# A change to a kernel

A Trainium2 kernel in raw Bass. Each change is traced through the code before it is run; then its result is given, and at the end why.

## The inputs

From the reference program:

~~~python
kernel_name = 'mk_decoder_postln_d1_seqx_r4_f8de18'
~~~

The reference program's inputs, by name, type and shape:

~~~text
x: float32 [8, 256, 256]
ctx_1024: float32 [8, 256, 256]
L0_attn_qkv_w: float32 [256, 768]
L0_attn_c1: float32 []
L0_attn_c2: float32 []
L0_attn_conv1_w: float32 [4, 1, 3]
L0_attn_gn_g: float32 [4]
L0_attn_gn_b: float32 [4]
L0_attn_conv2_w: float32 [1, 4, 3]
L0_attn_conv2_b: float32 [1]
L0_attn_ch_w1: float32 [256, 64]
L0_attn_ch_b1: float32 [64]
L0_attn_ch_w2: float32 [64, 256]
L0_attn_ch_b2: float32 [256]
L0_attn_proj_w: float32 [256, 256]
L0_attn_proj_b: float32 [256]
L0_xattn_Wq: float32 [256, 256]
L0_xattn_Wk: float32 [256, 256]
L0_xattn_Wv: float32 [256, 256]
L0_xattn_Wo: float32 [256, 256]
L0_xattn_W1: float32 [256, 256]
L0_xattn_b1: float32 [256]
L0_xattn_W2: float32 [256, 256]
L0_xattn_b2: float32 [256]
L0_xattn_ln1_g: float32 [256]
L0_xattn_ln1_b: float32 [256]
L0_xattn_ln2_g: float32 [256]
L0_xattn_ln2_b: float32 [256]
L0_ffn_in_proj_w: float32 [768, 256]
L0_ffn_in_proj_b: float32 [768]
L0_ffn_out_proj_w: float32 [256, 256]
L0_ffn_out_proj_b: float32 [256]
L0_ffn_ln1_g: float32 [256]
L0_ffn_ln1_b: float32 [256]
L0_ffn_ln2_g: float32 [256]
L0_ffn_ln2_b: float32 [256]
L0_ffn_w_group: float32 [256, 4]
L0_ffn_b_group: float32 [4]
L0_ffn_w_expert: float32 [4, 256, 2]
L0_ffn_b_expert: float32 [4, 2]
L0_ffn_w1: float32 [8, 256, 512]
L0_ffn_b1: float32 [8, 512]
L0_ffn_w2: float32 [8, 512, 256]
L0_ffn_b2: float32 [8, 256]
~~~

## The kernel

This version passes the check below. Parts that the changes do not touch are left out, as marked.

~~~python
from contextlib import ExitStack
import concourse.bass as bass
from concourse import mybir
# ... lines 4 to 9 stand in the diff
P = 128
B, S, D = 8, 256, 256
T = S // P
C = D // P
NT = B * T
H, HD = 16, 16
HC = H // C
G, EPG = 4, 2
E = G * EPG
F = 512
FC = F // P
CH4 = 4
R = D // 4
EPS = 1e-5
PAIRS = B // 2
TILES = NT + E - 1
ROW = 2 * D
# ... lines 27 to 32 left out
MM = ALU.mult
AD = ALU.add
SU = ALU.subtract
def build(nc, I, out):
# ... lines 37 to 41 left out
    vT_d = scratch("vT_d", (B, P, C * S))
    xc_d = scratch("xc_d", (B * S, ROW))
    outer = ExitStack()
    with outer:
        def sbo(name, shape, dt=F32):
            return outer.enter_context(nc.sbuf_tensor(name, shape, dt))
        ident = sbo("ident", [P, P])
        logit = sbo("logit", [P, NT, 12])
        stat = sbo("stat", [P, NT, 5])
        wtok = sbo("wtok", [P, T, B])
        xsum = sbo("xsum", [P, C, B])
        chan = sbo("chan", [P, C, B])
        nhalf = sbo("nhalf", [P, NT])
        bank = [outer.enter_context(nc.psum_tensor(f"bank{i}", [P, 512], F32)) for i in range(4)]
# ... lines 56 to 59 left out
        w1 = sbo("w1", [P, E, C, F])
        b2 = sbo("b2", [P, E, D])
# ... lines 62 to 78 left out
        gate_stage(nc, I, sem, ident, nhalf, stat, xsum, chan, wtok, dw, ahead, pT, pD, pS, vT_d)
        next_stage()
        attention_stage(nc, I, sem, ident, nhalf, chan, wtok, logit, dw, w1, b2, ahead, pT, pD, pW,
# ... lines 82 to 84 left out
        moe_stage(nc, I, sem, ident, nhalf, logit, w1, b2, bank, xc_d, out)
        next_stage()
def halves(t):
    return t[:, :, :].rearrange("p a b -> p (a b)")
def plain(pe, out, left, right, start=True, stop=True):
    n = len(left)
    last = None
    for c in range(n):
        last = pe.matmul(out, left[c], right[c], start=(start and c == 0), stop=(stop and c == n - 1))
    return last
def product(pe, out, left, right, start=True, stop=True):
    n = len(left)
    last = None
# ... lines 98 to 101 left out
        last = pe.matmul(out, ll, rh, start=False, stop=(stop and c == n - 1))
    return last
class Chain:
    def __init__(self, eng, semaphore, per=0, i=0, base=0):
        self.eng, self.sem, self.per, self.i, self.base, self.n = eng, semaphore, per, i, base, 0
    def __call__(self, ins):
        self.n += 1
        ins.then_inc(self.sem, 1)
        self.eng.wait_ge(self.sem, self.i * self.per + self.base + self.n)
def gate_stage(nc, I, sem, ident, nhalf, stat, xsum, chan, wtok, dw, ahead, pT, pD, pS, vT_d):
    with ExitStack() as ctx:
        def sb(name, shape, dt=F32):
            return ctx.enter_context(nc.sbuf_tensor("g_" + name, shape, dt))
# ... lines 115 to 124 left out
        tick = sb("tick", [P, 1])
        prod = sb("prod", [P, T, D])
        c12 = sb("c12", [P, 2])
        gw = {n: sb(n, s) for n, s in dict(c1w=[32, 3], c2w=[32, 3], gg=[32, 1], gb=[32, 1], cb=[8, 1],
                                           w1=[P, C, R], b1=[R, 1], w2=[R, D], b2=[P, C]).items()}
# ... lines 130 to 144 left out
        def sems(names):
            return (sem("g_" + n) for n in names.split())
        w_in, small_in, w_hi, w_lo, mask0, masks = sems("w_in small_in w_hi w_lo mask0 masks")
# ... lines 148 to 150 left out
        x_in, x_tr, x_hi, x_lo = lane("x_in"), lane("x_tr"), lane("x_hi"), lane("x_lo")
# ... lines 152 to 154 left out
        arep_ok, a_tr, st_ok, gm_mm, dev_ok, gv_mm, var_ok, rstd_ok, y_ok, y_mm = sems(
# ... lines 156 to 158 left out
        pX = pS[2:4]
# ... lines 160 to 162 left out
        def _(sp):
            sp.dma_start(w[:, :, :], I["qkv"].rearrange("(c p) n -> p c n", p=P)).then_inc(w_in, 16)
            with sp.Fori(0, PAIRS) as i:
                for l in range(2):
                    sp.wait_ge(x_tr[l], i + 1)
                    sp.dma_start(x[l][:, :, :], I["x"][bass.ds(2 * i + l, 1), :, :].rearrange(
                        "b (t p) d -> p (b t) d", p=P)).then_inc(x_in[l], 16)
            sp.dma_start(c12[:, :], I["c12"].partition_broadcast(P)).then_inc(small_in, 16)
            for n in ("c1w", "c2w", "gg", "gb", "cb", "b1", "w2", "b2"):
                sp.dma_start(gw[n][:, :], I["g_" + n]).then_inc(small_in, 16)
            sp.dma_start(gw["w1"][:, :, :], I["g_w1"].rearrange("(c p) n -> p c n", p=P)).then_inc(small_in, 16)
            for n in ORDER:
                if n not in (W_O, W_OB):
                    sp.dma_start(dw[:, n, :, :], I["wall"][n].rearrange("(c p) n -> p c n", p=P)).then_inc(dw_in, 16)
# ... lines 177 to 183 left out
            for l in range(2):
                sp.dma_start(ahead["cin"][l][:, :, :], I["ctx"][l].rearrange("(t p) d -> p t d", p=P)).then_inc(ahead_in, 16)
                sp.dma_start(ahead["x"][l][:, :, :], I["x"][l].rearrange("(t p) d -> p t d", p=P)).then_inc(ahead_in, 16)
            sp.dma_start(ahead["pos"][:, :, :], I["pe"].rearrange("(t p) d -> p t d", p=P)).then_inc(ahead_in, 16)
            sp.dma_start(ahead["rows"][:, :, :], I["rows"][0:11].rearrange("r d -> (r d)").partition_broadcast(P)
                         ).then_inc(ahead_in, 16)
            sp.dma_start(ahead["bfeat"][:, :, :], I["bfeat"]).then_inc(ahead_in, 16)
            sp.dma_start(chunk[:, :], I["chunk"]).then_inc(chunk_in, 16)
            sp.dma_start(ahead["part"][:, :], I["part"]).then_inc(ahead_in, 16)
            sp.dma_start(ahead["brow"][:, :], I["br"].partition_broadcast(P)).then_inc(ahead_in, 16)
            sp.dma_start(ahead["wr"][:, :, :], I["wr"].rearrange("(c p) n -> p c n", p=P)).then_inc(ahead_in, 16)
# ... lines 195 to 198 left out
        def _(pool):
# ... lines 200 to 205 left out
            pool.affine_select(out=ident[:, :], in_=ident[:, :], compare_op=ALU.not_equal, fill=1.0, base=0,
                               pattern=[[-1, P]], channel_multiplier=1).then_inc(masks, 1)
            pm = pairm[:, :].rearrange("p (g c) -> p g c", c=2)
            pool.affine_select(out=pm, in_=pm, compare_op=ALU.is_ge, fill=0.0, base=0,
                               pattern=[[-2, 16], [0, 2]], channel_multiplier=1).then_inc(masks, 1)
            for m in (selb, selq):
                pool.affine_select(out=m[:, :], in_=m[:, :], compare_op=ALU.is_ge, fill=0.0, base=0,
                                   pattern=[[-CH4, B]], channel_multiplier=1).then_inc(masks, 1)
            pool.wait_ge(masks, 4)
            pool.affine_select(out=pm, in_=pm, compare_op=ALU.is_ge, fill=0.0, base=1,
                               pattern=[[2, 16], [0, 2]], channel_multiplier=-1).then_inc(masks, 1)
            for m in (selb, selq):
                pool.affine_select(out=m[:, :], in_=m[:, :], compare_op=ALU.is_ge, fill=0.0, base=CH4 - 1,
                                   pattern=[[CH4, B]], channel_multiplier=-1).then_inc(masks, 1)
# ... lines 220 to 222 left out
        def _(pe):
# ... lines 224 to 290 left out
        def _(act):
# ... lines 292 to 324 left out
        def _(dve):
# ... lines 326 to 395 left out
            step(dve.tensor_scalar(hid0[:, :], pS[2][0:R, 0:B], 1.0 / S, gw["b1"][:, 0:1], MM, AD))
# ... lines 397 to 399 left out
            w1, w2 = gw["c1w"], gw["c2w"]
# ... lines 401 to 425 left out
                last = dve.tensor_scalar(ze[0][:, c, :], pS[3][:, c * B:(c + 1) * B], gw["b2"][:, c:c + 1], None, AD)
# ... lines 427 to 496 left out
def attention_stage(nc, I, sem, ident, nhalf, chan, wtok, logit, dw, w1, b2, ahead, pT, pD, pW,
                    vT_d, xc_d):
    with ExitStack() as ctx:
        def sb(name, shape, dt=F32):
            return ctx.enter_context(nc.sbuf_tensor("a_" + name, shape, dt))
        def both(name, shape, dt=F32):
            return [sb(f"{name}{l}", shape, dt) for l in range(2)]
        cin, x, pos, rows, brow, bfeat, chunk_r, part, wr = (
# ... lines 505 to 517 left out
        var, rstd = both("var", [P, T]), both("rstd", [P, T])
        tick = sb("tick", [P, 1])
        def one(name):
            return sem("a_" + name)
# ... lines 522 to 531 left out
        rs_ok = lane("rs_ok", 5)
# ... lines 533 to 585 left out
        def _(sp):
# ... lines 587 to 665 left out
        def _(pool):
            opened(pool, cin_ok, xb_ok, rs_ok, q_ok, x1b_ok, x2b_ok, x4b_ok, x4f_ok)
            ones = Chain(pool, ones_ok)
# ... lines 669 to 722 left out
        def _(pe):
# ... lines 724 to 732 left out
            def warm(bank, n):
                for _ in range(n):
                    pe.matmul(bank[:, 0:S], ident[:, :], dw[:, W_K, 0, :], start=True, stop=True)
# ... lines 736 to 740 left out
            def bias(n, bank):
# ... lines 742 to 937 left out
        def _(act):
# ... lines 939 to 974 left out
            def first(i, l, n):
                if n == 1:
# ... lines 977 to 981 left out
                    for c in range(C):
                        last_ = act.activation(thv[l][:, c, :], vT[l][:, c, :], ACT.Copy,
                                               scale=chan[:, c, 2 * i + l:2 * i + l + 1])
# ... lines 985 to 1000 left out
            def middle(i, l, n):
# ... lines 1002 to 1009 left out
                elif n == 10:
                    act.wait_ge(mm_w1[l].s, mm_w1[l].at(i, 0))
                    act.activation(halves(th[l]), pD[l][:, :], ACT.Relu).then_inc(hi_r[l].s, 1)
# ... lines 1013 to 1031 left out
        def _(dve):
# ... lines 1033 to 1068 left out
            def scaled(i, l, k, y, done, bias=None, out=None):
                dve.wait_ge(rs_ok[l].s, rs_ok[l].at(i, k))
# ... lines 1071 to 1081 left out
            def attention(i, l, a, beside):
                beside(0)
                for r in range(ROUNDS):
                    jj, t = divmod(r, T)
                    dve.wait_ge(s1.s, s1.at(i, number(l, a) + r))
                    dve.tensor_reduce(nmax[l][:, t, :].rearrange("p (h c q e) -> p h q c e", h=HALVES, c=C, q=2)[
                                          :, jj // 2, jj % 2, :, :],
                                      pW[r % 2][:, :].rearrange("p (c e s) -> p c e s", c=C, e=2),
                                      AX.X, ALU.max, negate=True).then_inc(mx.s, 1)
# ... lines 1091 to 1098 left out
            def maxima_lo(i, l, a, h):
                dve.wait_ge(mx_hi[l].s, mx_hi[l].at(i, 2 * a + h))
                dve.tensor_tensor(mrow[:, h, 1, :], pT[l][0:HC, h * S:(h + 1) * S],
                                  mrow[:, h, 0, :].bitcast(F32), SU).then_inc(mx_lo[l].s, 1)
# ... lines 1103 to 1137 left out
            def middle(i, l, n):
# ... lines 1139 to 1142 left out
                elif n == 5:
                    scaled(i, l, 1, x2, ln1, bias=R_XB1)
# ... lines 1145 to 1158 left out
                elif n == 26:
                    dve.wait_ge(mm_v[l].s, mm_v[l].at(i, 1))
                    dve.tensor_tensor(va[l][:, :, :, 0:HD],
                                      pD[l][:, :].rearrange("p (t h d) -> p t h d", t=T, h=H),
                                      rows[:, R_BV, :].rearrange("p (h d) -> p h d", h=H).unsqueeze(1
                                          ).to_broadcast([P, T, H, HD]), AD).then_inc(va_b[l].s, 1)
            def last(i, l, n):
                if n == 4:
                    dve.wait_ge(mm_o[l].s, mm_o[l].at(i, 1))
                    normed(i, l, pD, R_FG1, cen_o, 1)
                elif n == 5:
                    scaled(i, l, 4, x2, ln1, bias=R_FB1)
                elif n == 9:
                    dve.wait_ge(mm_r[l].s, mm_r[l].at(i, 0))
                    dve.tensor_tensor(logit[:, (2 * i + l) * T:(2 * i + l + 1) * T, :],
                                      pD[l][:, 0:T * 12].rearrange("p (t n) -> p t n", t=T),
                                      brow[:, :].unsqueeze(1).to_broadcast([P, T, 12]), AD).then_inc(lg_ok[l].s, 1)
            walk(dve, AT_DVE, attention, own, tail, first, middle, last)
XB, UB = 11, 4
AHEAD = 8
def moe_stage(nc, I, sem, ident, nhalf, logit, w1, b2, bank, xc_d, out):
    with ExitStack() as ctx:
        def sb(name, shape, dt=F32):
            return ctx.enter_context(nc.sbuf_tensor("m_" + name, shape, dt))
# ... lines 1183 to 1235 stand in the diff
            if c >= 0:
# ... lines 1237 to 1304 stand in the diff
                    done(pe, xT_ok, c)
                    for k in range(C):
                        last = pe.transpose(pX[l][:, k * P:(k + 1) * P], xs[(c + 2) % XB][:, k * P:(k + 1) * P], ident[:, :])
# ... lines 1308 to 1336 stand in the diff
            act.wait_ge(g_in, 1)
# ... lines 1338 to 1470 stand in the diff
                done(dve, z_ok, c - 2)
                dve.tensor_tensor(y[c % 2][:, :], pY[c % 2][:, 0:D], b2[:, bass.ds(e, 1), :].rearrange("p o f -> p (o f)"), AD
                                  ).then_inc(y_ok, 1)
            def first_b(c):
                done(dve, y_ok, c)
                done(dve, c_ok, c - 2)
                dve.scalar_tensor_tensor(z[c % 2][:, :], y[c % 2][:, :], gates[:, c:c + 1], xs[c % XB][:, 0:D],
                                         MM, AD).then_inc(z_ok, 1)
            def first_c(c):
                done(dve, z_ok, c)
                dve.bn_stats(bn1[c % 2][:, :], z[c % 2][:, :]).then_inc(s1_ok, 1)
            def first_d(c):
                done(dve, s1_ok, c)
# ... lines 1484 to 1497 stand in the diff
                dve.bn_stats(bn2[c % 2][:, :], u[c % UB][:, :]).then_inc(s2_ok, 1)
            def second_c(c):
                done(dve, s2_ok, c)
# ... lines 1501 to 1514 stand in the diff
                if there(c - 3):
                    shift(c - 3)
                if there(c - 1):
                    first_a(c - 1)
                if there(c - 2):
                    second_c(c - 2)
                if there(c - 1):
                    first_b(c - 1)
                if there(c - 2):
                    second_d(c - 2)
                if there(c - 1):
                    first_c(c - 1)
                    first_d(c - 1)
                    first_e(c - 1)
def layouts(inputs):
    import numpy as np
# ... lines 1531 to 1534 left out
    a["g_c1w"] = np.tile(g["L0_attn_conv1_w"].reshape(CH4, 3), (B, 1))
    a["g_c2w"] = np.tile(g["L0_attn_conv2_w"].reshape(CH4, 3), (B, 1))
    a["g_gg"] = np.tile(g["L0_attn_gn_g"].reshape(CH4, 1), (B, 1))
    a["g_gb"] = np.tile(g["L0_attn_gn_b"].reshape(CH4, 1), (B, 1))
    a["g_cb"] = np.tile(g["L0_attn_conv2_b"].reshape(1, 1), (B, 1))
# ... lines 1540 to 1551 left out
    a["wr"] = np.concatenate([f_("w_group"), f_("w_expert").transpose(1, 0, 2).reshape(D, E)], 1)
    a["br"] = np.concatenate([f_("b_group"), f_("b_expert").reshape(E)])
    a["bfeat"] = np.stack([x_("b1"), by_head(bi[0:D]), by_head(bi[D:2 * D])], 1).reshape(C, P, 3).transpose(0, 2, 1)
    a["bfeat"] = np.concatenate([a["bfeat"]] * 2)
    a["chunk"] = np.tile(np.repeat(np.eye(C, dtype=np.float32), S, axis=1), (2, 1))
    a["part"] = np.repeat(np.eye(2, dtype=np.float32), C, axis=0)
    a["rows"] = np.stack([g["L0_attn_proj_b"], x_("b2"), bi[2 * D:], f_("out_proj_b"), x_("ln1_g"), x_("ln1_b"),
                          x_("ln2_g"), x_("ln2_b"), f_("ln1_g"), f_("ln1_b"), f_("ln2_b"), f_("ln2_g")])
    a["w1"], a["b1"], a["w2"], a["b2"] = f_("w1"), f_("b1"), f_("w2"), f_("b2")
    a["cst"] = np.concatenate([P * np.arange(NT), np.arange(TILES)]).astype(np.float32)
    pos = np.arange(S, dtype=np.float32)[:, None]
# ... lines 1563 to 1568 left out
def kernel(**inputs):
# ... lines 1570 to 1572 left out
    arrays, I = {}, {}
    for name, a in layouts(inputs).items():
        arrays[f"in_{name}_dram"] = a
        I[name] = nc.dram_tensor(f"in_{name}_dram", a.shape, mybir.dt.from_np(a.dtype), kind="ExternalInput").ap()
# ... lines 1577 to 1580 left out
~~~

## The check

Each version is built for the chip and then run in the instruction-level simulator with its race detector on. The run must end, and the outputs must be finite and agree with the reference within bounds. A version can fail by a data race, a semaphore race, a deadlock, NaN or inf, wrong values, a read of memory that it has not written, or a refusal by the build. The simulator fills memory that was never written with NaN and refuses most reads of bytes that still belong to an earlier tile.

## Change 1, to the kernel above

~~~diff
--- before.py
+++ after.py
@@ -4,6 +4,7 @@
 F32 = mybir.dt.float32
 F32R = mybir.dt.float32r
 I32 = mybir.dt.int32
+BF16 = mybir.dt.bfloat16
 ALU = mybir.AluOpType
 ACT = mybir.ActivationFunctionType
 AX = mybir.AxisListType
@@ -1183,53 +1184,65 @@
         def some(n, name, shape, dt=F32):
             return [sb(f"{name}{l}", shape, dt) for l in range(n)]
         w2 = sb("w2", [P, E, FC, D])
-        b1 = sb("b1", [P, E, F])
-        past = sb("past", [P, NT, TILES + 1])
-        want = sb("want", [P, NT, 3, TILES])
-        place = sb("place", [P, NT, P])
-        line = sb("line", [P, P])
-        gate = sb("gate", [P, NT])
-        gates = sb("gates", [P, TILES])
-        free = sb("free", [P, TILES])
+        b1r = sb("b1r", [E * FC, P])
+        b1T = sb("b1T", [P, E, FC])
         gain = sb("gain", [P, D])
         cst = sb("cst", [P, NT + TILES])
-        low, ones = sb("low", [P, P]), sb("ones", [P, P])
-        gl, gx, gp, raw, ohg = (sb(n, [P, NT, G]) for n in "gl gx gp raw ohg".split())
-        el, ee, ep, pick = (sb(n, [P, NT, G, EPG]) for n in "el ee ep pick".split())
-        esel, ohe = sb("esel", [P, NT, EPG]), sb("ohe", [P, NT, EPG])
-        r16 = some(6, "r", [P, NT])
-        em, es = sb("em", [P, NT, G]), sb("es", [P, NT, G])
-        oh = sb("oh", [P, NT, E])
-        cum = some(2, "cum", [P, NT, E])
-        rank = sb("rank", [P, NT, E])
+        ones, nup = sb("ones", [P, P], BF16), sb("nup", [P, P], BF16)
+        weight = sb("weight", [P, E])
+        keep = sb("keep", [P, E, NT])
+        one9 = sb("one9", [P, E + 1])
+        floor = sb("floor", [P, TILES])
+        line, pnum = sb("line", [P, P]), sb("pnum", [P, 2])
+        gmax, emax = sb("gmax", [P, NT]), sb("emax", [P, NT, G])
+        raw, rawe = sb("raw", [P, NT, G]), sb("rawe", [P, NT, E])
+        key, key2, kmax = sb("key", [P, NT, E]), sb("key2", [P, NT, E]), sb("kmax", [P, NT])
+        oh = sb("oh", [P, NT, E], BF16)
+        cum, rank, rank2 = sb("cum", [P, E, NT]), sb("rank", [P, E, NT]), sb("rank2", [P, E, NT])
         cmp_n = sb("cmp_n", [P, E, NT])
-        ntile = some(4, "ntile", [P, E])
-        start = sb("start", [P, E])
-        cmp_t = sb("cmp_t", [P, TILES, E])
-        texp = sb("texp", [P, TILES])
-        texp_i = sb("texp_i", [P, TILES], I32)
-        after, token = sb("after", [P, 1]), sb("token", [P, NT])
+        ntile, edge = sb("ntile", [P, E + 1]), sb("edge", [P, E + 1])
+        pos, tile1, slot = sb("pos", [P, NT]), sb("tile1", [P, NT]), sb("slot", [P, NT])
+        past = sb("past", [P, NT, TILES + 1])
+        want = sb("want", [P, NT, 3, TILES], BF16)
+        place = sb("place", [P, NT, P], BF16)
+        cmp_t, texp, texp_i = sb("cmp_t", [P, TILES, E]), sb("texp", [P, TILES]), sb("texp_i", [P, TILES], I32)
         ids, oids = sb("ids", [P, TILES], I32), sb("oids", [P, TILES], I32)
+        idn, idf = sb("idn", [P, TILES]), sb("idf", [P, TILES])
+        free = sb("free", [P, TILES])
+        gl, gx, gs = sb("gl", [P, NT, G]), sb("gx", [P, NT, G]), sb("gs", [P, NT])
+        el, ee, es = sb("el", [P, NT, G, EPG]), sb("ee", [P, NT, G, EPG]), sb("es", [P, NT, G])
+        esel, et, gate = sb("esel", [P, NT, E]), some(2, "et", [P, NT]), sb("gate", [P, NT])
+        wantg = sb("wantg", [P, NT, TILES])
+        place32 = sb("place32", [P, NT, P])
+        gates = sb("gates", [P, TILES])
         xs = some(XB, "xs", [P, ROW])
-        xT, hb, hT = some(2, "xT", [P, C, P]), some(2, "hb", [P, F]), some(2, "hT", [P, FC, P])
+        xT, hT = some(2, "xT", [P, C, P]), some(2, "hT", [P, FC, P])
+        w1t = some(2, "w1t", [P, C, F])
         y, z, u, o = some(2, "y", [P, D]), some(2, "z", [P, D]), some(UB, "u", [P, D]), some(2, "o", [P, D])
         bn1, bn2 = some(2, "bn1", [P, 6]), some(2, "bn2", [P, 6])
         mv1, mv2 = some(2, "mv1", [P, 2]), some(UB, "mv2", [P, 2])
-        var1, var2 = some(2, "var1", [P, 1]), some(UB, "var2", [P, 1])
-        rstd1, rstd2, mr = some(2, "rstd1", [P, 1]), some(UB, "rstd2", [P, 1]), some(UB, "mr", [P, 1])
-        tick = sb("tick", [P, 1])
+        var, rstd, mr = some(UB, "var", [P, 2]), some(UB, "rstd", [P, 2]), some(UB, "mr", [P, 1])
         def one(name):
             return sem("m_" + name)
-        w_in, b_in, c_in, m0, masks, cst_in = (one(n) for n in "w_in b_in c_in m0 masks cst_in".split())
-        g_in, g_ex, e_in, e_ex, oh_ok, cnt_mm, line_mm, want_ok, place_ok, id_mm, id_ok, oid_ok, tab_ok, rch = (
-            one(n) for n in "g_in g_ex e_in e_ex oh_ok cnt_mm line_mm want_ok place_ok id_mm id_ok oid_ok tab_ok rch".split())
+        w_in, b_in, c_in, cst_in, m0, weight_ok, masks, keep_ok = (
+            one(n) for n in "w_in b_in c_in cst_in m0 weight_ok masks keep_ok".split())
+        gmax_ok, emax_ok, raw_ok, rawe_ok, key_ok, key2_ok, kmax_ok, oh_ok = (
+            one(n) for n in "gmax_ok emax_ok raw_ok rawe_ok key_ok key2_ok kmax_ok oh_ok".split())
+        g_in, g_ex, e_in, e_ex, gs_ok, es_ok, line_mm, cnt_mm, b1_tr, b1_ok = (
+            one(n) for n in "g_in g_ex e_in e_ex gs_ok es_ok line_mm cnt_mm b1_tr b1_ok".split())
+        cum_ok, cmp_ok, rank_ok, ntile_ok, edge_ok, rank2_ok, pos_ok, past_ok, tile_ok, slot_ok = (
+            one(n) for n in "cum_ok cmp_ok rank_ok ntile_ok edge_ok rank2_ok pos_ok past_ok tile_ok slot_ok".split())
+        pnum_ok, floor_ok, line_ok, want_ok, wantp_ok, wantn_ok, place_ok, place32_ok = (
+            one(n) for n in "pnum_ok floor_ok line_ok want_ok wantp_ok wantn_ok place_ok place32_ok".split())
+        id_mm, idn_ok, id_ok, oid_ok, tab_ok, gate_ok, wantg_ok, gate_mm, gates_ok, tch, gch = (
+            one(n) for n in "id_mm idn_ok id_ok oid_ok tab_ok gate_ok wantg_ok gate_mm gates_ok tch gch".split())
         xs_in = [one(f"xs_in{b}") for b in range(XB)]
         out_w = [one(f"out_w{l}") for l in range(2)]
-        x_tr, h_mm, h_tr, y_mm, xT_ok, hb_ok, hT_ok, o_ok, rs1_ok, rs2_ok = (
-            one(n) for n in "x_tr h_mm h_tr y_mm xT_ok hb_ok hT_ok o_ok rs1_ok rs2_ok".split())
+        x_tr, h_mm, y_mm, xT_ok, w1_ok, hT_ok, o_ok, rs_ok = (
+            one(n) for n in "x_tr h_mm y_mm xT_ok w1_ok hT_ok o_ok rs_ok".split())
         y_ok, z_ok, s1_ok, a1_ok, c_ok, var1_ok, u_ok, s2_ok, a2_ok, var2_ok, mr_ok = (
             one(n) for n in "y_ok z_ok s1_ok a1_ok c_ok var1_ok u_ok s2_ok a2_ok var2_ok mr_ok".split())
-        pX, pH, pHT, pY = bank[0:2], bank[2:4], bank[4:6], bank[6:8]
+        pX, pH, pG, pY = bank[0:2], bank[2:4], bank[4:6], bank[6:8]
         def there(c):
             return 0 <= c < TILES
         def done(eng, semaphore, c):
@@ -1237,68 +1250,97 @@
                 eng.wait_ge(semaphore, c + 1)
         def expert(eng, c):
             return eng.value_load(texp_i[0:1, c:c + 1], min_val=0, max_val=E - 1)
+        def flat(t):
+            return t[:, :, :].rearrange("p a b -> p (a b)")
         block = ctx.enter_context(nc.Block())
         @block.sync
         def _(sp):
             sp.dma_start(cst[:, :], I["cst"].partition_broadcast(P)).then_inc(cst_in, 16)
-            sp.dma_start(b1[:, :, :], I["b1"].partition_broadcast(P)).then_inc(b_in, 16)
-            sp.dma_start(w2[:, :, :, :], I["w2"].rearrange("e (c p) f -> p e c f", p=P)).then_inc(w_in, 16)
+            sp.dma_start(b1r[:, :], I["b1"].rearrange("e (m p) -> (e m) p", p=P)).then_inc(b_in, 16)
+            for e in range(E):
+                sp.dma_start(w2[:, e, :, :], I["w2"][e].rearrange("(c p) f -> p c f", p=P)).then_inc(w_in, 16)
             for l in range(2):
                 sp.wait_ge(out_w[l], 16 * ((TILES + 1 - l) // 2))
         @block.gpsimd
         def _(pool):
-            pool.memset(low[:, :], 1.0).then_inc(m0, 1)
+            for e in range(E):
+                last = pool.memset(weight[:, e:e + 1], float(E - e))
+            last.then_inc(weight_ok, 1)
             pool.memset(ones[:, :], 1.0).then_inc(m0, 1)
-            pool.wait_ge(m0, 2)
-            pool.affine_select(out=low[:, :], in_=low[:, :], compare_op=ALU.is_ge, fill=0.0, base=-1,
-                               pattern=[[1, P]], channel_multiplier=-1).then_inc(masks, 1)
+            pool.memset(nup[:, :], -1.0).then_inc(m0, 1)
+            pool.memset(keep[:, :, :], 1.0).then_inc(m0, 1)
+            pool.memset(one9[:, :], 1.0).then_inc(m0, 1)
+            pool.memset(ntile[:, 0:1], 0.0).then_inc(m0, 1)
+            pool.memset(past[:, :, TILES:TILES + 1], 0.0).then_inc(m0, 1)
+            pool.wait_ge(m0, 6)
+            pool.affine_select(out=nup[:, :], in_=nup[:, :], compare_op=ALU.is_ge, fill=0.0, base=0,
+                               pattern=[[-1, P]], channel_multiplier=1).then_inc(masks, 1)
+            pool.memset(keep[:, :, 0:1], 0.0).then_inc(keep_ok, 1)
             def gather(c):
                 done(pool, u_ok, c - XB)
                 pool.indirect_dma_start(out=xs[c % XB][:, :], out_offset=None, in_=xc_d,
                                         in_offset=bass.IndirectOffsetOnAxis(ap=ids[:, c:c + 1], axis=0)
                                         ).then_inc(xs_in[c % XB], 16)
+            def powers(c):
+                a, b = (0 if there(c) else 1), (2 if there(c - 1) else 1)
+                if there(c):
+                    done(pool, var1_ok, c)
+                if there(c - 1):
+                    done(pool, var2_ok, c - 1)
+                done(pool, o_ok, c - 1 - UB)
+                pool.tensor_tensor(rstd[c % UB][:, a:b], var[c % UB][:, a:b], nhalf[:, a:b], ALU.pow).then_inc(rs_ok, 1)
             pool.wait_ge(id_ok, 1)
             for c in range(AHEAD):
                 gather(c)
             flat_out = out.rearrange("b s d -> (b s) d")
-            for c in range(TILES + 4):
+            for c in range(TILES + 2):
                 if there(c + AHEAD):
                     gather(c + AHEAD)
-                if there(c):
-                    done(pool, var1_ok, c)
-                    pool.tensor_tensor(rstd1[c % 2][:, :], var1[c % 2][:, :], nhalf[:, 0:1], ALU.pow).then_inc(rs1_ok, 1)
-                if there(c - 1):
-                    done(pool, var2_ok, c - 1)
-                    done(pool, o_ok, c - 1 - UB)
-                    pool.tensor_tensor(rstd2[(c - 1) % UB][:, :], var2[(c - 1) % UB][:, :], nhalf[:, 0:1], ALU.pow
-                                       ).then_inc(rs2_ok, 1)
-                if there(c - 3):
-                    if c == 3:
+                if c <= TILES:
+                    powers(c)
+                if there(c - 2):
+                    if c == 2:
                         pool.wait_ge(oid_ok, 1)
-                    done(pool, o_ok, c - 3)
+                    done(pool, o_ok, c - 2)
                     pool.indirect_dma_start(out=flat_out, out_offset=bass.IndirectOffsetOnAxis(
-                                                ap=oids[:, c - 3:c - 2], axis=0),
-                                            in_=o[(c - 3) % 2][:, :], in_offset=None, bounds_check=B * S - 1,
-                                            oob_is_err=False).then_inc(out_w[(c - 3) % 2], 16)
+                                                ap=oids[:, c - 2:c - 1], axis=0),
+                                            in_=o[c % 2][:, :], in_offset=None, bounds_check=B * S - 1,
+                                            oob_is_err=False).then_inc(out_w[c % 2], 16)
         @block.tensor
         def _(pe):
-            pe.wait_ge(m0, 2)
+            def warm(n):
+                for _ in range(n):
+                    pe.matmul(pY[1][:, 0:D], ident[:, :], b2[:, 0, :], start=True, stop=True)
+            warm(6)
+            pe.wait_ge(m0, 6)
             pe.wait_ge(masks, 1)
-            pe.matmul(bank[5][:, 0:P], ones[:, :], low[:, :], start=True, stop=True).then_inc(line_mm, 1)
+            pe.matmul(pG[1][:, 0:P], ones[:, :], nup[:, :], start=True, stop=True).then_inc(line_mm, 1)
+            pe.wait_ge(b_in, 16)
+            pe.transpose(pH[0][:, 0:E * FC], b1r[:, :], ident[0:E * FC, 0:E * FC]).then_inc(b1_tr, 1)
             pe.wait_ge(oh_ok, 1)
-            flat = oh[:, :, :].rearrange("p n e -> p (n e)")
-            pe.matmul(bank[6][:, 0:NT * E], low[:, :], flat, start=True, stop=True)
-            pe.matmul(bank[7][:, 0:NT * E], ones[:, :], flat, start=True, stop=True).then_inc(cnt_mm, 1)
-            pe.wait_ge(want_ok, 3)
+            by_expert = oh[:, :, :].rearrange("p n e -> p e n")
+            pe.matmul(pY[0][:, 0:NT * E].rearrange("p (e n) -> p e n", e=E), ones[:, :], by_expert, start=True, stop=True)
+            pe.matmul(pG[0][:, 0:NT * E].rearrange("p (e n) -> p e n", e=E), nup[:, :], by_expert, start=True, stop=True
+                      ).then_inc(cnt_mm, 1)
+            warm(10)
+            pe.wait_ge(want_ok, 1)
+            pe.wait_ge(wantp_ok, 1)
+            pe.wait_ge(wantn_ok, 1)
             for n in range(NT):
                 if n % 4 == 0:
                     pe.wait_ge(place_ok, n // 4 + 1)
-                last = pe.matmul(bank[0][:, 0:3 * TILES], place[:, n, :], want[:, n, :, :].rearrange("p k c -> p (k c)"),
+                last = pe.matmul(pX[0][:, 0:3 * TILES], place[:, n, :], want[:, n, :, :].rearrange("p k c -> p (k c)"),
                                  start=(n == 0), stop=(n == NT - 1))
             last.then_inc(id_mm, 1)
+            pe.wait_ge(wantg_ok, 1)
+            pe.wait_ge(place32_ok, 1)
+            for n in range(NT):
+                last = pe.matmul(pG[1][:, 0:TILES], place32[:, n, :], wantg[:, n, :], start=(n == 0), stop=(n == NT - 1))
+            last.then_inc(gate_mm, 1)
             pe.wait_ge(tab_ok, 1)
             pe.wait_ge(oid_ok, 1)
-            for c in range(-2, TILES + 1):
+            pe.wait_ge(b1_ok, 1)
+            for c in range(-2, TILES):
                 if there(c + 2):
                     l = c % 2
                     pe.wait_ge(xs_in[(c + 2) % XB], 16 * ((c + 2) // XB + 1))
@@ -1308,29 +1350,26 @@
                     last.then_inc(x_tr, 1)
                 if there(c + 1):
                     l = (c + 1) % 2
-                    e = expert(pe, c + 1)
-                    done(pe, hb_ok, c - 1)
+                    done(pe, hT_ok, c - 1)
                     done(pe, xT_ok, c + 1)
-                    plain(pe, pH[l][:, :], [xT[l][:, k, :] for k in range(C)],
-                          [w1[:, bass.ds(e, 1), k, :].rearrange("p o f -> p (o f)") for k in range(C)]
-                          ).then_inc(h_mm, 1)
-                if there(c - 1):
-                    l = (c - 1) % 2
-                    e = expert(pe, c - 1)
-                    done(pe, y_ok, c - 3)
-                    done(pe, hT_ok, c - 1)
-                    if c == 1:
-                        pe.wait_ge(w_in, 16)
+                    done(pe, w1_ok, c + 1)
+                    if c == 0:
+                        pe.wait_ge(gates_ok, 1)
+                    for m in range(FC):
+                        last = plain(pe, (pH, pG)[l][m // 2][:, m % 2 * P:(m % 2 + 1) * P],
+                                     [w1t[l][:, k, m * P:(m + 1) * P] for k in range(C)], [xT[l][:, k, :] for k in range(C)])
+                        if m % 2 == 1:
+                            last.then_inc(h_mm, 1)
+                if there(c):
+                    l = c % 2
+                    e = expert(pe, c)
+                    done(pe, y_ok, c - 2)
+                    done(pe, hT_ok, c)
+                    if c == 0:
+                        pe.wait_ge(w_in, 16 * E)
                     plain(pe, pY[l][:, 0:D], [hT[l][:, k, :] for k in range(FC)],
                           [w2[:, bass.ds(e, 1), k, :].rearrange("p o f -> p (o f)") for k in range(FC)]
                           ).then_inc(y_mm, 1)
-                if there(c):
-                    l = c % 2
-                    done(pe, hb_ok, c)
-                    done(pe, hT_ok, c - 2)
-                    for k in range(FC):
-                        last = pe.transpose(pHT[l][:, k * P:(k + 1) * P], hb[l][:, k * P:(k + 1) * P], ident[:, :])
-                    last.then_inc(h_tr, 1)
         @block.scalar
         def _(act):
             act.dma_start(gain[:, :], I["rows"][R_FG2].partition_broadcast(P)).then_inc(c_in, 16)
@@ -1338,133 +1377,150 @@
             act.activation(gx[:, :, :], gl[:, :, :], ACT.Exp).then_inc(g_ex, 1)
             act.wait_ge(e_in, 1)
             act.activation(ee[:, :, :, :], el[:, :, :, :], ACT.Exp).then_inc(e_ex, 1)
-            for c in range(-2, TILES + 4):
+            act.wait_ge(b1_tr, 1)
+            act.activation(flat(b1T), pH[0][:, 0:E * FC], ACT.Copy).then_inc(b1_ok, 1)
+            act.wait_ge(want_ok, 1)
+            act.wait_ge(pnum_ok, 2)
+            act.activation(want[:, :, 0, :], want[:, :, 2, :], ACT.Copy, scale=pnum[:, 1:2]).then_inc(wantp_ok, 1)
+            act.wait_ge(place_ok, 4)
+            act.activation(flat(place32), flat(place), ACT.Copy).then_inc(place32_ok, 1)
+            act.wait_ge(tab_ok, 1)
+            e = {}
+            for c in range(2):
+                e[c] = expert(act, c)
+                act.activation(halves(w1t[c]), w1[:, bass.ds(e[c], 1), :, :].rearrange("p o c f -> p (o c f)"), ACT.Copy
+                               ).then_inc(w1_ok, 1)
+            for c in range(-2, TILES + 2):
                 if there(c + 2):
                     l = c % 2
                     done(act, x_tr, c + 2)
-                    done(act, h_mm, c)
+                    done(act, h_mm, 2 * c + 1)
                     act.activation(halves(xT[l]), pX[l][:, 0:D], ACT.Copy).then_inc(xT_ok, 1)
-                if there(c):
-                    l = c % 2
-                    done(act, h_tr, c)
-                    done(act, y_mm, c - 2)
-                    act.activation(halves(hT[l]), pHT[l][:, :], ACT.Relu).then_inc(hT_ok, 1)
-                if there(c - 3):
-                    k = c - 3
+                if c >= 0 and there(c + 2):
+                    e[c % 2] = expert(act, c + 2)
+                    act.activation(halves(w1t[l]), w1[:, bass.ds(e[c % 2], 1), :, :].rearrange("p o c f -> p (o c f)"),
+                                   ACT.Copy).then_inc(w1_ok, 1)
+                if there(c - 2):
+                    k = c - 2
                     done(act, mr_ok, k)
                     if k >= 2:
                         act.wait_ge(out_w[k % 2], 16 * (k // 2))
-                    act.activation(o[k % 2][:, :], u[k % UB][:, :], ACT.Identity, scale=rstd2[k % UB][:, 0:1],
+                    act.activation(o[k % 2][:, :], u[k % UB][:, :], ACT.Identity, scale=rstd[(k + 1) % UB][:, 1:2],
                                    bias=mr[k % UB][:, 0:1]).then_inc(o_ok, 1)
+                if there(c + 1):
+                    l = (c + 1) % 2
+                    done(act, y_mm, c - 1)
+                    for m in range(FC):
+                        if m % 2 == 0:
+                            done(act, h_mm, 2 * (c + 1) + m // 2)
+                        last = act.activation(hT[l][:, m, :], (pH, pG)[l][m // 2][:, m % 2 * P:(m % 2 + 1) * P], ACT.Relu,
+                                              bias=b1T[:, bass.ds(e[l], 1), m:m + 1].rearrange("p o m -> p (o m)"))
+                    last.then_inc(hT_ok, 1)
         @block.vector
         def _(dve):
-            step = Chain(dve, rch)
-            def flat(t):
-                return t[:, :, :].rearrange("p a b -> p (a b)")
             lg = logit[:, :, 0:G]
             le = logit[:, :, G:G + E].rearrange("p n (g e) -> p n g e", g=G)
-            step(dve.tensor_reduce(r16[0][:, :], lg, AX.X, ALU.max))
-            dve.tensor_tensor(gl[:, :, :], lg, r16[0][:, :].unsqueeze(2).to_broadcast([P, NT, G]), SU).then_inc(g_in, 1)
-            step(dve.tensor_reduce(em[:, :, :], le, AX.X, ALU.max))
-            dve.tensor_tensor(el[:, :, :, :], le, em[:, :, :].unsqueeze(3).to_broadcast([P, NT, G, EPG]), SU
+            by_group = lambda t: t[:, :, :].rearrange("p n (g e) -> p n g e", g=G)
+            dve.tensor_reduce(gmax[:, :], lg, AX.X, ALU.max).then_inc(gmax_ok, 1)
+            dve.tensor_reduce(emax[:, :, :], le, AX.X, ALU.max).then_inc(emax_ok, 1)
+            dve.wait_ge(emax_ok, 1)
+            dve.tensor_tensor(by_group(rawe), le, emax[:, :, :].unsqueeze(3).to_broadcast([P, NT, G, EPG]), ALU.is_ge
+                              ).then_inc(rawe_ok, 1)
+            dve.wait_ge(gmax_ok, 1)
+            dve.tensor_tensor(raw[:, :, :], lg, gmax[:, :].unsqueeze(2).to_broadcast([P, NT, G]), ALU.is_ge
+                              ).then_inc(raw_ok, 1)
+            dve.wait_ge(weight_ok, 1)
+            dve.wait_ge(rawe_ok, 1)
+            dve.tensor_tensor(key[:, :, :], rawe[:, :, :], weight[:, :].unsqueeze(1).to_broadcast([P, NT, E]), MM
+                              ).then_inc(key_ok, 1)
+            dve.tensor_tensor(gl[:, :, :], lg, gmax[:, :].unsqueeze(2).to_broadcast([P, NT, G]), SU).then_inc(g_in, 1)
+            dve.wait_ge(raw_ok, 1)
+            dve.wait_ge(key_ok, 1)
+            dve.tensor_tensor(by_group(key2), by_group(key), raw[:, :, :].unsqueeze(3).to_broadcast([P, NT, G, EPG]), MM
+                              ).then_inc(key2_ok, 1)
+            dve.tensor_tensor(el[:, :, :, :], le, emax[:, :, :].unsqueeze(3).to_broadcast([P, NT, G, EPG]), SU
                               ).then_inc(e_in, 1)
+            dve.wait_ge(key2_ok, 1)
+            dve.tensor_reduce(kmax[:, :], key2[:, :, :], AX.X, ALU.max).then_inc(kmax_ok, 1)
+            dve.wait_ge(kmax_ok, 1)
+            dve.tensor_tensor(oh[:, :, :], key2[:, :, :], kmax[:, :].unsqueeze(2).to_broadcast([P, NT, E]), ALU.is_equal
+                              ).then_inc(oh_ok, 1)
+            dve.wait_ge(masks, 1)
+            dve.tensor_reduce(pnum[:, 0:1], nup[:, :], AX.X, AD, negate=True).then_inc(pnum_ok, 1)
+            dve.wait_ge(cst_in, 16)
+            dve.tensor_scalar(floor[:, :], cst[:, NT:], float(P), None, MM).then_inc(floor_ok, 1)
+            dve.wait_ge(pnum_ok, 1)
+            dve.tensor_scalar(pnum[:, 1:2], pnum[:, 0:1], -1.0, None, AD).then_inc(pnum_ok, 1)
+            dve.wait_ge(line_mm, 1)
+            dve.tensor_copy(line[:, :], pG[1][:, 0:P]).then_inc(line_ok, 1)
+            dve.wait_ge(cnt_mm, 1)
+            dve.wait_ge(keep_ok, 1)
+            dve.tensor_tensor_scan(flat(cum), flat(keep), pY[0][:, 0:NT * E], 0.0, MM, AD).then_inc(cum_ok, 1)
+            dve.wait_ge(cum_ok, 1)
+            dve.tensor_tensor(cmp_n[:, :, :], cum[:, :, NT - 1:NT].to_broadcast([P, E, NT]),
+                              cst[:, 0:NT].unsqueeze(1).to_broadcast([P, E, NT]), ALU.is_gt).then_inc(cmp_ok, 1)
+            dve.tensor_tensor(flat(rank), flat(cum), pG[0][:, 0:NT * E], AD).then_inc(rank_ok, 1)
+            dve.wait_ge(cmp_ok, 1)
+            dve.tensor_reduce(ntile[:, 1:E + 1], cmp_n[:, :, :], AX.X, AD).then_inc(ntile_ok, 1)
+            dve.wait_ge(m0, 6)
+            dve.wait_ge(ntile_ok, 1)
+            dve.tensor_tensor_scan(edge[:, :], one9[:, :], ntile[:, :], 0.0, MM, AD).then_inc(edge_ok, 1)
+            dve.wait_ge(rank_ok, 1)
+            dve.wait_ge(edge_ok, 1)
+            dve.scalar_tensor_tensor(rank2[:, :, :], edge[:, 0:E].unsqueeze(2).to_broadcast([P, E, NT]), float(P),
+                                     rank[:, :, :], MM, AD).then_inc(rank2_ok, 1)
+            dve.wait_ge(rank2_ok, 1)
+            dve.tensor_tensor(rank[:, :, :], rank2[:, :, :], oh[:, :, :].rearrange("p n e -> p e n"), MM).then_inc(rank_ok, 1)
+            dve.wait_ge(rank_ok, 2)
+            dve.tensor_reduce(pos[:, :], rank[:, :, :].rearrange("p e n -> p n e"), AX.X, AD).then_inc(pos_ok, 1)
+            dve.wait_ge(floor_ok, 1)
+            dve.wait_ge(pos_ok, 1)
+            over = past[:, :, 0:TILES]
+            dve.tensor_tensor(over, pos[:, :].unsqueeze(2).to_broadcast([P, NT, TILES]),
+                              floor[:, :].unsqueeze(1).to_broadcast([P, NT, TILES]), ALU.is_ge).then_inc(past_ok, 1)
+            dve.wait_ge(past_ok, 1)
+            dve.tensor_tensor(want[:, :, 2, :], over, past[:, :, 1:], SU).then_inc(want_ok, 1)
+            dve.tensor_reduce(tile1[:, :], over, AX.X, AD).then_inc(tile_ok, 1)
+            dve.wait_ge(want_ok, 1)
+            dve.tensor_tensor(want[:, :, 1, :], want[:, :, 2, :], cst[:, 0:NT].unsqueeze(2).to_broadcast([P, NT, TILES]), MM
+                              ).then_inc(wantn_ok, 1)
+            dve.wait_ge(tile_ok, 1)
+            dve.scalar_tensor_tensor(slot[:, :], tile1[:, :], -float(P), pos[:, :], MM, AD).then_inc(slot_ok, 1)
+            dve.wait_ge(line_ok, 1)
+            dve.wait_ge(slot_ok, 1)
+            for n in range(0, NT, 4):
+                dve.tensor_tensor(place[:, n:n + 4, :], line[:, :].unsqueeze(1).to_broadcast([P, 4, P]),
+                                  slot[:, n:n + 4].unsqueeze(2).to_broadcast([P, 4, P]), ALU.is_equal).then_inc(place_ok, 1)
+            step = Chain(dve, tch)
+            step(dve.tensor_tensor(cmp_t[:, :, :], cst[:, NT:].unsqueeze(2).to_broadcast([P, TILES, E]),
+                                   edge[:, 1:].unsqueeze(1).to_broadcast([P, TILES, E]), ALU.is_ge))
+            step(dve.tensor_reduce(texp[:, :], cmp_t[:, :, :], AX.X, AD))
+            dve.tensor_scalar(texp_i[:, :], texp[:, :], float(E - 1), None, ALU.min).then_inc(tab_ok, 1)
+            dve.wait_ge(id_mm, 1)
+            dve.tensor_copy(idn[:, :], pX[0][:, TILES:2 * TILES]).then_inc(idn_ok, 1)
+            dve.wait_ge(idn_ok, 1)
+            dve.tensor_tensor(ids[:, :], pX[0][:, 0:TILES], idn[:, :], AD).then_inc(id_ok, 1)
+            step = Chain(dve, gch)
             dve.wait_ge(g_ex, 1)
-            step(dve.tensor_reduce(r16[1][:, :], gx[:, :, :], AX.X, AD))
-            step(dve.reciprocal(r16[2][:, :], r16[1][:, :]))
-            step(dve.tensor_tensor(gp[:, :, :], gx[:, :, :], r16[2][:, :].unsqueeze(2).to_broadcast([P, NT, G]), MM))
-            step(dve.tensor_reduce(r16[3][:, :], gp[:, :, :], AX.X, ALU.max))
-            step(dve.tensor_tensor(raw[:, :, :], gp[:, :, :], r16[3][:, :].unsqueeze(2).to_broadcast([P, NT, G]),
-                                   ALU.is_ge))
-            def col(t, j):
-                return t[:, :, j:j + 1].rearrange("p n o -> p (n o)")
-            step(dve.tensor_copy(col(ohg, 0), col(raw, 0)))
-            step(dve.tensor_scalar(r16[4][:, :], col(raw, 0), -1.0, 1.0, MM, AD))
-            for j in range(1, G):
-                step(dve.tensor_tensor(col(ohg, j), col(raw, j), r16[4][:, :], MM))
-                step(dve.tensor_tensor(r16[4][:, :], r16[4][:, :], col(ohg, j), SU))
+            dve.tensor_reduce(gs[:, :], gx[:, :, :], AX.X, AD).then_inc(gs_ok, 1)
             dve.wait_ge(e_ex, 1)
             step(dve.tensor_reduce(es[:, :, :], ee[:, :, :, :], AX.X, AD))
-            step(dve.reciprocal(flat(em), flat(es)))
-            step(dve.tensor_tensor(ep[:, :, :, :], ee[:, :, :, :],
-                                   em[:, :, :].unsqueeze(3).to_broadcast([P, NT, G, EPG]), MM))
-            step(dve.tensor_tensor(pick[:, :, :, :], ep[:, :, :, :],
-                                   ohg[:, :, :].unsqueeze(3).to_broadcast([P, NT, G, EPG]), MM))
-            step(dve.tensor_reduce(esel[:, :, :], pick[:, :, :, :].rearrange("p n g e -> p n e g"), AX.X, AD))
-            step(dve.tensor_reduce(r16[5][:, :], esel[:, :, :], AX.X, ALU.max))
-            step(dve.tensor_tensor(col(ohe, 0), col(esel, 0), col(esel, 1), ALU.is_ge))
-            step(dve.tensor_scalar(col(ohe, 1), col(ohe, 0), -1.0, 1.0, MM, AD))
-            step(dve.tensor_tensor(gate[:, :], r16[3][:, :], r16[5][:, :], MM))
-            dve.tensor_tensor(oh[:, :, :].rearrange("p n (g e) -> p n g e", g=G),
-                              ohg[:, :, :].unsqueeze(3).to_broadcast([P, NT, G, EPG]),
-                              ohe[:, :, :].unsqueeze(2).to_broadcast([P, NT, G, EPG]), MM).then_inc(oh_ok, 1)
-            dve.wait_ge(masks, 1)
-            dve.wait_ge(cst_in, 16)
-            step(dve.tensor_reduce(after[:, :], low[:, :], AX.X, AD))
-            step(dve.tensor_scalar(token[:, :], cst[:, 0:NT], after[:, 0:1], float(P - 1), SU, AD))
-            dve.memset(past[:, :, TILES:TILES + 1], 0.0)
-            dve.wait_ge(line_mm, 1)
-            step(dve.tensor_scalar(line[:, :], bank[5][:, 0:P], -float(P), None, AD))
-            dve.wait_ge(cnt_mm, 1)
-            step(dve.tensor_copy(flat(cum[0]), bank[7][:, 0:NT * E]))
-            src, shift = 0, 1
-            while shift < NT:
-                a, b_ = cum[src], cum[1 - src]
-                step(dve.tensor_copy(b_[:, 0:shift, :], a[:, 0:shift, :]))
-                step(dve.tensor_tensor(b_[:, shift:, :], a[:, shift:, :], a[:, 0:NT - shift, :], AD))
-                src, shift = 1 - src, 2 * shift
-            total = cum[src]
-            step(dve.tensor_tensor(flat(rank), bank[6][:, 0:NT * E], flat(total), AD))
-            step(dve.tensor_tensor(flat(rank), bank[7][:, 0:NT * E], flat(rank), SU))
-            dve.wait_ge(cst_in, 16)
-            step(dve.tensor_tensor(cmp_n[:, :, :], total[:, NT - 1, :].unsqueeze(2).to_broadcast([P, E, NT]),
-                                   cst[:, 0:NT].unsqueeze(1).to_broadcast([P, E, NT]), ALU.is_gt))
-            step(dve.tensor_reduce(ntile[0][:, :], cmp_n[:, :, :], AX.X, AD))
-            src, shift = 1, 1
-            step(dve.tensor_copy(ntile[1][:, :], ntile[0][:, :]))
-            while shift < E:
-                a, b_ = ntile[src], ntile[3 - src]
-                step(dve.tensor_copy(b_[:, 0:shift], a[:, 0:shift]))
-                step(dve.tensor_tensor(b_[:, shift:], a[:, shift:], a[:, 0:E - shift], AD))
-                src, shift = 3 - src, 2 * shift
-            ends = ntile[src]
-            step(dve.tensor_tensor(ntile[3][:, :], ends[:, :], ntile[0][:, :], SU))
-            step(dve.tensor_scalar(start[:, :], ntile[3][:, :], float(P), None, MM))
-            step(dve.tensor_tensor(rank[:, :, :], start[:, :].unsqueeze(1).to_broadcast([P, NT, E]), rank[:, :, :], SU))
-            step(dve.tensor_tensor(rank[:, :, :], rank[:, :, :], oh[:, :, :], MM))
-            step(dve.tensor_reduce(r16[0][:, :], rank[:, :, :], AX.X, AD))
-            over = past[:, :, 0:TILES]
-            step(dve.tensor_scalar(r16[1][:, :], r16[0][:, :], 1.0 / P, None, MM))
-            step(dve.tensor_tensor(over, r16[1][:, :].unsqueeze(2).to_broadcast([P, NT, TILES]),
-                                   cst[:, NT:].unsqueeze(1).to_broadcast([P, NT, TILES]), ALU.is_ge))
-            step(dve.tensor_reduce(r16[2][:, :], over, AX.X, AD))
-            step(dve.scalar_tensor_tensor(r16[4][:, :], r16[2][:, :], -float(P), r16[0][:, :], MM, AD))
-            dve.tensor_tensor(want[:, :, 2, :], over, past[:, :, 1:], SU).then_inc(want_ok, 1)
-            dve.wait_ge(want_ok, 1)
-            for k, what in enumerate((token, gate)):
-                dve.tensor_tensor(want[:, :, k, :], want[:, :, 2, :], what[:, :].unsqueeze(2).to_broadcast([P, NT, TILES]), MM
-                                  ).then_inc(want_ok, 1)
-            for n in range(0, NT, 4):
-                dve.tensor_tensor(place[:, n:n + 4, :], line[:, :].unsqueeze(1).to_broadcast([P, 4, P]),
-                                  r16[4][:, n:n + 4].unsqueeze(2).to_broadcast([P, 4, P]), ALU.is_equal).then_inc(place_ok, 1)
-            step(dve.tensor_tensor(cmp_t[:, :, :], cst[:, NT:].unsqueeze(2).to_broadcast([P, TILES, E]),
-                                   ends[:, :].unsqueeze(1).to_broadcast([P, TILES, E]), ALU.is_ge))
-            step(dve.tensor_reduce(texp[:, :], cmp_t[:, :, :], AX.X, AD))
-            step(dve.tensor_scalar(texp[:, :], texp[:, :], float(E - 1), None, ALU.min))
-            dve.tensor_copy(texp_i[:, :], texp[:, :]).then_inc(tab_ok, 1)
+            step(dve.tensor_tensor(by_group(esel), by_group(oh), es[:, :, :].unsqueeze(3).to_broadcast([P, NT, G, EPG]), MM))
+            step(dve.tensor_reduce(et[0][:, :], esel[:, :, :], AX.X, AD))
+            dve.wait_ge(gs_ok, 1)
+            step(dve.tensor_tensor(et[1][:, :], et[0][:, :], gs[:, :], MM))
+            dve.reciprocal(gate[:, :], et[1][:, :]).then_inc(gate_ok, 1)
+            dve.wait_ge(gate_ok, 1)
+            dve.tensor_tensor(wantg[:, :, :], want[:, :, 2, :], gate[:, :].unsqueeze(2).to_broadcast([P, NT, TILES]), MM
+                              ).then_inc(wantg_ok, 1)
+            step(dve.tensor_tensor(idf[:, :], pX[0][:, 0:TILES], idn[:, :], AD))
+            step(dve.tensor_scalar(free[:, :], pX[0][:, 2 * TILES:3 * TILES], -float(B * S), float(B * S), MM, AD))
+            dve.tensor_tensor(oids[:, :], free[:, :], idf[:, :], AD).then_inc(oid_ok, 1)
+            dve.wait_ge(gate_mm, 1)
+            dve.tensor_copy(gates[:, :], pG[1][:, 0:TILES]).then_inc(gates_ok, 1)
+            dve.wait_ge(gates_ok, 1)
             dve.wait_ge(tab_ok, 1)
-            dve.wait_ge(id_mm, 1)
-            dve.tensor_copy(ids[:, :], bank[0][:, 0:TILES]).then_inc(id_ok, 1)
-            step(dve.tensor_scalar(free[:, :], bank[0][:, 2 * TILES:3 * TILES], -float(B * S), float(B * S), MM, AD))
-            step(dve.tensor_copy(gates[:, :], bank[0][:, TILES:2 * TILES]))
-            dve.tensor_tensor(oids[:, :], free[:, :], bank[0][:, 0:TILES], AD).then_inc(oid_ok, 1)
-            dve.wait_ge(b_in, 16)
             dve.wait_ge(c_in, 16)
-            def inner(c):
-                e = expert(dve, c)
-                done(dve, h_mm, c)
-                done(dve, h_tr, c - 2)
-                dve.tensor_tensor(hb[c % 2][:, :], pH[c % 2][:, :], b1[:, bass.ds(e, 1), :].rearrange("p o f -> p (o f)"), AD
-                                  ).then_inc(hb_ok, 1)
             def first_a(c):
                 e = expert(dve, c)
                 done(dve, y_mm, c)
@@ -1484,14 +1540,14 @@
                 dve.bn_aggr(mv1[c % 2][:, :], bn1[c % 2][:, :]).then_inc(a1_ok, 1)
             def first_e(c):
                 done(dve, a1_ok, c)
-                dve.tensor_scalar(var1[c % 2][:, :], mv1[c % 2][:, 1:2], EPS, None, AD).then_inc(var1_ok, 1)
+                dve.tensor_scalar(var[c % UB][:, 0:1], mv1[c % 2][:, 1:2], EPS, None, AD).then_inc(var1_ok, 1)
                 dve.scalar_tensor_tensor(z[c % 2][:, :], z[c % 2][:, :], mv1[c % 2][:, 0:1], gain[:, :], SU, MM
                                          ).then_inc(c_ok, 1)
             def second_a(c):
-                done(dve, rs1_ok, c)
+                done(dve, rs_ok, c)
                 done(dve, c_ok, c)
                 done(dve, o_ok, c - UB)
-                dve.scalar_tensor_tensor(u[c % UB][:, :], z[c % 2][:, :], rstd1[c % 2][:, 0:1], xs[c % XB][:, D:ROW],
+                dve.scalar_tensor_tensor(u[c % UB][:, :], z[c % 2][:, :], rstd[c % UB][:, 0:1], xs[c % XB][:, D:ROW],
                                          MM, AD).then_inc(u_ok, 1)
             def second_b(c):
                 done(dve, u_ok, c)
@@ -1501,14 +1557,12 @@
                 dve.bn_aggr(mv2[c % UB][:, :], bn2[c % 2][:, :]).then_inc(a2_ok, 1)
             def second_d(c):
                 done(dve, a2_ok, c)
-                dve.tensor_scalar(var2[c % UB][:, :], mv2[c % UB][:, 1:2], EPS, None, AD).then_inc(var2_ok, 1)
+                dve.tensor_scalar(var[(c + 1) % UB][:, 1:2], mv2[c % UB][:, 1:2], EPS, None, AD).then_inc(var2_ok, 1)
             def shift(c):
-                done(dve, rs2_ok, c)
-                dve.scalar_tensor_tensor(mr[c % UB][:, :], mv2[c % UB][:, 0:1], -1.0, rstd2[c % UB][:, :], MM, MM
+                done(dve, rs_ok, c + 1)
+                dve.scalar_tensor_tensor(mr[c % UB][:, :], mv2[c % UB][:, 0:1], -1.0, rstd[(c + 1) % UB][:, 1:2], MM, MM
                                          ).then_inc(mr_ok, 1)
-            for c in range(-1, TILES + 3):
-                if there(c + 1):
-                    inner(c + 1)
+            for c in range(1, TILES + 3):
                 if there(c - 2):
                     second_a(c - 2)
                     second_b(c - 2)
~~~

### Trace

1. Hunks in the diff's order.
- A `BF16` name is added.
- Buffers: the broadcast `b1` and `hb` go. `b1r`, `b1T`, `w1t`, `wantg`, `place32`, `keep`, `edge`, `weight` come in, and `want`, `place`, `oh`, `ones`, `nup` become BF16.
- `var`, `rstd` become [P,2] times UB.
- Semaphores are renamed and added. `pHT` becomes `pG` (banks 4, 5).
- SP: `w2` arrives in 8 DMAs, and `b1` as 32 rows.
- Pool: new constants, a shared `powers(c)`, and a scatter one iteration earlier.
- PE: warm matmuls, count and id matmuls in BF16, a gate matmul, and transposed H.
- ACT: b1T, want[0], place32, w1t copies, and hT with bias.
- DVE: routing rewritten, with scans. `inner` is gone and the loop starts at 1.

2. Space. Per partition, removed: b1 16384, hb 4096, want 2208, place 4096, plus small routing tiles. Added: w1t 8192, place32 8192, wantg 1472, and small tiles. No material growth.
Semaphores in this stage: 8+8+10+10+8+11 = 55, plus 11+2+8+11 = 87, against 54 before. The core has 256, of which some are reserved. The `sem` helper and the other stages' full lists are left out, so the total cannot be formed.

3. Pool constants. `m0` is incremented by ones, nup, keep, one9, ntile[0:1] and the past column, which is 6, matching `wait_ge(m0, 6)`. `keep[:, :, 0:1]` is zeroed after that wait and DVE waits `keep_ok`. `weight` increments only on its last memset. Each Q7 core takes the instructions in order and the last one completes when all cores finish, so the earlier ones are done.

4. Is the mask arithmetic right? nup[p,j] = -1 where p>=j. `ones`^T·nup gives line[j] = -(128-j) = j-128. The row sum negated gives pnum0 = p+1, and pnum1 = p. G[q] = -count(p>=q), and cum is inclusive over n, so cum+G = earlier tiles' count + count(p<q), a zero-based rank.
edge is the scan of [0, ntile...], so edge[0:E] are starts and edge[1:] are ends. pos = 128*edge + rank. tile1 = tile+1, so slot = pos-128*tile1 = offset-128, which equals `line`. Consistent.

5. BF16 exactness. want[0] is p at most 127, want[1] is 128*n at most 1920 with n at most 15, and want[2], place and oh are 0/1. All are exact in bf16, and sums form in fp32 PSUM. Gates use wantg and place32 in F32. No reduction writes a bf16 output, and each BF16 matmul has two BF16 operands.

6. Selection. key2 is (8-e) times both max masks. kmax is positive and weights are distinct, so `is_equal` yields one expert per token with the lowest index winning, as the old code did. The gate was (1/gs)(1/es), since the largest exp is 1. `et1 = es*gs` then reciprocal gives the same.

7. Same-engine reads after writes on DVE. raw, rawe, key, key2, kmax, cum, cmp, ntile, edge, rank (1 then 2), rank2, pos, past, tile, slot and line each have a wait before the first read. The scan reads one PSUM input, `rank` one, and `ids` one, because idn was copied out first. `idf` and `free` are Chain steps before oids.

8. Do ACT and DVE race on `want`? ACT writes want[:, :, 0, :], DVE writes index 1, and both read index 2 after `want_ok`. Bytes are disjoint (46-byte runs), and PE waits want_ok, wantp_ok, wantn_ok. No byte is shared.

9. Banks before the loop.
- Bank 5 holds line. DVE reads it before place, and the gate matmul comes after wantg_ok, later in DVE order.
- Bank 2 holds the b1 transpose, [32,128] to [128,32]. ACT reads it after b1_tr and PE waits b1_ok.
- Bank 6 and bank 4 hold the counts. DVE has finished both before oid_ok, which PE waits for.
- Bank 0 holds ids, and PE waits oid_ok before transposing into it.
- Warm writes bank 7, which DVE does not read in routing. It reads b2, loaded in an earlier stage. DVE's `first_a` also reads b2 with no wait of its own; the stage boundary is left out.

10. H loop. Tile t even uses banks 2, 3 and t odd uses 4, 5. Within a bank, chunk m=0 closes before m=1 starts. The second start clears bits only, so the first result survives.
h_mm gains 2 per tile. ACT reads m=0,1 after count 2t+1 and m=2,3 after 2t+2. At t=0 these are 1 and 2; at t=22, 45 and 46. Reading the first bank while PE writes the second touches different banks. Reuse for t waits hT_ok of t-2. Tile 1 is the first to touch bank 5, and `if c == 0: pe.wait_ge(gates_ok, 1)` covers it.

11. xT and w1t for tile c+2 overwrite tile c. `done(act, h_mm, 2 * c + 1)` waits 2c+2, both halves of tile c. hT for c+1 waits y_mm(c-1). Register table: loop c=0 sets e[0] to tile 2's expert while hT uses e[1] for tile 1; loop c=1 sets e[1] to tile 3's while hT uses e[0] for tile 2. Right experts.
The bias read of b1T follows ACT's own write. PE waits b1_ok before its loop and ACT waits h_mm, so it is ordered. A register-offset bias resembles the `chan` scale indexed by `i` in attention, which runs there if `i` is a register.

12. Layout: lhsT = w1t [d, f chunk] and rhs = xT [d, tokens] give [f, tokens], so hT[:, m, :] is right, and b1T[f, e, m] is the per-partition bias. w2 has 8 DMAs on one semaphore, and PE waits for 128, the full total.

13. powers. Column 0 of slot c%4 is tile c; column 1 is tile c-1, written by second_d at (c-1+1)%4. powers(0) touches only column 0; powers(23) only column 1, giving rs_ok 24, which shift(22) waits for.
Column 1 reuse: powers(c) overwrites tile c-5, and `done(pool, o_ok, c - 1 - UB)` waits for that. Column 0 overwrites tile c-4, whose second_a completed before DVE passed its u_ok wait and issued var1(c). var reuse is likewise behind rs_ok(c-1). mv2 and mr are behind o_ok(c-4).

14. Can the shared powers deadlock? powers(c) needs var1(c) and var2(c-1), both in DVE iteration c+1. Earlier in that iteration, second_a(c-1) and shift(c-2) need only powers(c-1). first_a(c) needs y_mm(c), which needs hT(c) from ACT loop c-1. That ACT loop's o(c-3) needs shift(c-3), DVE iteration c, which needs powers(c-2). All indices fall.
ACT o(k) waits for the store of k-2, in Pool loop k, after powers(k). powers(k) needs hT(k) from ACT loop k-1, earlier than loop k+2 which holds o(k). No cycle.

15. Ends. DVE runs 1..25: shift(22) at 25. Pool runs 0..24: store 22 at 24. SP waits for 12 and 11 stores, matching 23 tiles. ACT ends at 24 with o(22).

16. Setup cycle check. PE id matmul needs wantp from ACT, which needs b1_tr (PE, earlier), want_ok and pnum_ok 2. DVE passes these before waiting id_mm. place32 needs place_ok 4, also before. Closed.

17. Forecast: no fault shows. The riskiest new access is H writing bank 5 over the gates, closed by `pe.wait_ge(gates_ok, 1)`. The remaining doubt is the unseen semaphore total and builder limits.

Verdict before the run: it passes the check (chance of passing: 82 in 100).

### Result

The version passed the check.

## Why change 1 passed

A near version failed with a data race:

~~~text
PsumBankConflict: PSUM bank conflict (core 0): Activation READ(bank2) and the earlier PE WRITE(bank2) both use PSUM bank 2, partitions 0-31, and nothing orders them: the earlier instruction is PE instruction #2756 and engine Activation is only synchronized with PE instructions through #2750.
Prior Instruction I-7449 :  PE Matmult out=[dt.float32@bank2_set+384:[[512, 128], [1, 128]]] in=[dt.float32@m_xT0_set+128:[[256, 128], [1, 128]], dt.float32@m_w1t0_set+896:[[1024, 128], [1, 128]]] start_tensor_calc=False stop_tensor_calc=True tile_size=(128, 128) tile_position=(0, 0)  update:S[m_h_mm]++1
[cut]
~~~

From that version to this one:

~~~diff
--- before.py
+++ after.py
@@ -1354,7 +1354,11 @@
                     done(pe, xT_ok, c + 1)
                     done(pe, w1_ok, c + 1)
+                    if c == 0:
+                        pe.wait_ge(gates_ok, 1)
                     for m in range(FC):
-                        plain(pe, pH[l][:, m * P:(m + 1) * P], [w1t[l][:, k, m * P:(m + 1) * P] for k in range(C)],
-                              [xT[l][:, k, :] for k in range(C)]).then_inc(h_mm, 1)
+                        last = plain(pe, (pH, pG)[l][m // 2][:, m % 2 * P:(m % 2 + 1) * P],
+                                     [w1t[l][:, k, m * P:(m + 1) * P] for k in range(C)], [xT[l][:, k, :] for k in range(C)])
+                        if m % 2 == 1:
+                            last.then_inc(h_mm, 1)
                 if there(c):
                     l = c % 2
@@ -1391,5 +1395,5 @@
                     l = c % 2
                     done(act, x_tr, c + 2)
-                    done(act, h_mm, 4 * c + 3)
+                    done(act, h_mm, 2 * c + 1)
                     act.activation(halves(xT[l]), pX[l][:, 0:D], ACT.Copy).then_inc(xT_ok, 1)
                 if c >= 0 and there(c + 2):
@@ -1408,6 +1412,7 @@
                     done(act, y_mm, c - 1)
                     for m in range(FC):
-                        done(act, h_mm, 4 * (c + 1) + m)
-                        last = act.activation(hT[l][:, m, :], pH[l][:, m * P:(m + 1) * P], ACT.Relu,
+                        if m % 2 == 0:
+                            done(act, h_mm, 2 * (c + 1) + m // 2)
+                        last = act.activation(hT[l][:, m, :], (pH, pG)[l][m // 2][:, m % 2 * P:(m % 2 + 1) * P], ACT.Relu,
                                               bias=b1T[:, bass.ds(e[l], 1), m:m + 1].rearrange("p o m -> p (o m)"))
                     last.then_inc(hT_ok, 1)
~~~

The easiest place to break was ACT evacuating H while PE still fills it. A PE write and an ACT read of one bank, same partitions, need an order even at disjoint columns. The message enforces this, and the Trainium skill's PSUM page says hardware raises PSUM_COLLISION on such an overlap.

The near version put all four chunks of a tile in `pH[l][:, m * P:(m + 1) * P]` and incremented `h_mm` per chunk. ACT waited `4 * (c + 1) + m`, so it could read one chunk while PE wrote a later one. The named PE write fits: `bank2_set+384` with `m_w1t0_set+896` (512 + 384) is k=1 of m=3, in tile buffer 0. The ACT read is cut; likely it was an earlier chunk of the same tile.

Here `(pH, pG)[l][m // 2]` gives each pair its own bank. `if m % 2 == 1: last.then_inc(h_mm, 1)` signals only when the pair is complete, and ACT waits `2 * (c + 1) + m // 2`. PE's next writes go to the other bank, and reuse for tile c+1 waits `done(pe, hT_ok, c - 1)`. Because pG is now used, `pe.wait_ge(gates_ok, 1)` keeps tile 1 off bank 5 until the gates are copied. The xT reuse wait becomes `2 * c + 1`, both pairs.

The trace in hindsight. The forecast was right. Step 10 decided it: two increments per tile, counts 1 and 2 at tile 0, 45 and 46 at tile 22, with reads and writes in different banks.

Step 14 is false in "second_a(c-1) and shift(c-2) need only powers(c-1)". second_a(c-1) also waits `c_ok` of c-1 and, through `done(dve, o_ok, c - UB)`, o(c-5). That adds no cycle: o(c-5) is in ACT loop c-3, before hT(c) in loop c-1.

Step 17 ranked the bank 5 gates first; the near run failed on the bank 2 pairing instead.

The pass settles for the simulator and build the semaphore total of step 2, the b2 load of step 9 and the register-offset bias of step 11, which rested on left-out lines or analogy.

To carry over. When a PSUM evacuation is split so that ACT starts before PE finishes the tile, check that each semaphore increment closes a whole bank or that PE's next write to that bank within the tile waits for ACT's read, that the bank's reuse for a later tile waits for ACT's read too, and that any bank newly borrowed for this waits for its former reader.
